# A change to a kernel

A Trainium2 kernel in raw Bass. Each change is traced through the code before it is run; then its result is given, and at the end why.

## The inputs

The reference program's inputs, by name, type and shape:

~~~text
L0_attn_a_x: float32 [8, 512, 512]
L0_attn_a_W_x: float32 [160, 512]
L0_attn_a_W_dt: float32 [512, 128]
L0_attn_a_b_dt: float32 [512]
L0_attn_a_A_log: float32 [512, 16]
L0_attn_a_D_param: float32 [512]
L0_attn_b_Wq: float32 [512, 512]
L0_attn_b_bq: float32 [512]
L0_attn_b_Wk: float32 [128, 512]
L0_attn_b_bk: float32 [128]
L0_attn_b_Wv: float32 [128, 512]
L0_attn_b_bv: float32 [128]
L0_attn_b_Wo: float32 [512, 512]
L0_attn_b_bo: float32 [512]
L0_ffn_gate_w: float32 [64, 512]
L0_ffn_w_gate: float32 [64, 512, 352]
L0_ffn_w_up: float32 [64, 512, 352]
L0_ffn_w_down: float32 [64, 352, 512]
L0_ffn_sw_gate: float32 [512, 704]
L0_ffn_sw_up: float32 [512, 704]
L0_ffn_sw_down: float32 [704, 512]
~~~

## The kernel

This version passes the check below. Parts that the changes do not touch are left out, as marked.

~~~python
from contextlib import ExitStack
import numpy as np
import concourse.bass as bass
from concourse import mybir
FP32 = mybir.dt.float32
BF16 = mybir.dt.bfloat16
I32 = mybir.dt.int32
ALU = mybir.AluOpType
ACT = mybir.ActivationFunctionType
AXIS_X = mybir.AxisListType.X
P = 128
BATCH, SEQ, H = 8, 512, 512
T = BATCH * SEQ
NT = T // P
QT = SEQ // P
HC = H // P
NSTATE, DT_RANK = 16, 128
HEADS, KV_HEADS, HEAD = 16, 4, 32
KV = KV_HEADS * HEAD
REP = HEADS // KV_HEADS
# ... lines 21 to 33 left out
NG = 2
Y_BANKS, DA_BANKS, S_BANKS = (0, 1), (2, 3, 4), [5, 6, 7]
# ... lines 36 to 40 left out
SC = (SHARED + P - 1) // P
LAST_S = SHARED - (SC - 1) * P
OUT = 3
# ... lines 44 to 49 left out
NXA, NSC = 3, 6
DIRECT = (6, 5)
RING_W, RING_X, RING_Y = (5, 4), (3, 2), (4, 2)
BESIDE_SCAN = 7
class Signal:
    def __init__(self, prog, name, keys, by=1, shared=False):
        self.shared = shared
        self.sem = prog.ctx.enter_context(prog.nc.semaphore(name))
        self.name, self.by, self.keys, self.sent = name, by, list(keys), 0
# ... lines 59 to 61 left out
    def up(self, *key):
        assert self.shared or self.keys[self.sent:self.sent + 1] == [key], (self.name, key, self.sent)
        self.sent += 1
        return self.sem, self.by
class Ring:
# ... lines 67 to 69 left out
        self.made = Signal(prog, name + "_made", products)
# ... lines 71 to 77 left out
    def before(self, *key):
        i = self.index[key] - len(self.banks)
        return self.products[i] if i >= 0 else None
class Queue:
    def __init__(self, engine):
        self.engine, self.past = engine, {}
    def wait_ge(self, signal, *key):
        value = signal.value[key]
        if self.past.get(signal.name, 0) < value:
            self.past[signal.name] = value
            self.engine.wait_ge(signal.sem, value)
    def wait_bank(self, ring, *key):
        before = ring.before(*key)
        if before is not None:
            self.wait_ge(ring.taken(*before), *before)
# ... lines 93 to 95 left out
    def cut(self, shape, dt=FP32):
# ... lines 97 to 162 left out
def scan_plan():
    plan = [("x_in", 0), ("scan_w",)]
    for step in prepare_steps(0):
# ... lines 166 to 168 left out
    coming, beside = iter(()), iter(())
# ... lines 170 to 178 left out
    for k in range(NSTEP + 2):
        if k + 1 < NSTEP:
            plan += [("feed", k + 1)]
        if k < NSTEP:
# ... lines 183 to 186 left out
            if k % STEPS == 8 and b + 1 < BATCH:
                coming = prepare_steps(b + 1)
# ... lines 189 to 230 left out
def rest_plan(m, fronted, done, early):
    nw, nx = RING_W[m], RING_X[m]
    ahead = nw - 2
    plan = [("route_w", m)]
# ... lines 235 to 250 left out
        for step in front_steps(m, q):
# ... lines 252 to 258 left out
        for step in front(0):
            plan += step
    for q in range(BATCH):
        coming = list(front(fronts[q])) if q < len(fronts) else []
        plan += [("route0", m, q)]
        for step in coming[:3]:
# ... lines 265 to 267 left out
        for step in coming[3:]:
# ... lines 269 to 281 left out
    for p in range(NPAIR + 1):
# ... lines 283 to 291 left out
            if p + 1 < NPAIR:
                plan += [("xturn", m, p + 1)]
            plan += spend(len(units) - left * (NPAIR - 1 - p) // NPAIR)
            if p + 1 + nx < NPAIR:
                plan += [("gather", m, p + 1 + nx)]
        if p > 0:
# ... lines 298 to 348 stand in the diff
        self.signals = []
        base = ctx.enter_context(nc.sbuf_tensor("arena", [P, ARENA], FP32))
        self.bank = [ctx.enter_context(nc.psum_tensor(f"bank{i}", [P, BANK], FP32)) for i in range(8)]
        scan, done = scan_plan()
        first = rest_plan(0, BESIDE_SCAN, done, (1, 0, 1))
        second = rest_plan(1, 0, [], (3, 3, 1))
        stages = [scan, first, attention_plan(), second]
        self.plan = [("constants",)]
        for i, stage in enumerate(stages):
            self.plan += stage + [("barrier", i)]
        self.memory(Arena(base))
        self.semaphores(stages)
    def memory(self, sb):
# ... lines 362 to 365 left out
        self.turned = [sb.cut([HC, BANK]) for _ in range(2)]
        self.ff_xnT = [{q: self.turned[q % 2] for q in range(BESIDE_SCAN)}, {}]
        after = sb.at
# ... lines 369 to 405 left out
        self.dtx = [sb.cut([HC, SEQ]) for _ in range(2)]
# ... lines 407 to 438 left out
    def attention_memory(self, sb):
        self.wq, self.wk, self.wv = sb.cut([HC, H]), sb.cut([HC, KV]), sb.cut([HC, KV])
        self.wo = sb.cut([HC, H])
# ... lines 442 to 448 left out
        self.vv = [sb.cut([QT, KV]) for _ in range(2)]
        self.sc = [sb.cut([SEQ]) for _ in range(NSC)]
        self.pr = [sb.cut([KV_HEADS, COLS]) for _ in range(2)]
        self.prT = sb.cut([KV_HEADS, COLS])
        self.nb, self.den, self.rden = (sb.cut([2, KV_HEADS]) for _ in range(3))
        self.yT = sb.cut([REP, SEQ])
        self.a_work = self.norm_work(sb)
    def keys(self, *kinds, parts=None):
        found = [i[1:] for i in self.plan if i[0] in kinds]
        return found if parts is None else [(*k, p) for k in found for p in parts]
    def counter(self, name, *kinds, parts=None, by=1, where=None):
        keys = self.keys(*kinds, parts=parts)
        return Signal(self, name, [k for k in keys if where is None or where(*k)], by)
    def semaphores(self, stages):
        sig = self.counter
        made_by = {"turn": "turn", "bc": "bc", "dtr": "dtr", "dt": "dt", "gate": "gate", "sg": "sg", "su": "su",
                   "sd": "sd", "fold": "fold", "merge": "merge", "lists": "lists", "xturn": "xturn", "down": "down", "proj": "proj",
                   "values": "values", "pflip": "pflip", "weigh": "weigh", "wo": "wo"}
        taken_by = {"turned": ("turn", "act"), "bc_out": ("bc", "act"), "dtr_out": ("dtr", "act"),
# ... lines 468 to 475 stand in the diff
            products, takes = [], []
            for kind, *key in stage:
                if kind in made_by:
# ... lines 479 to 485 stand in the diff
            self.rings.append(Ring(self, f"ring{i}", banks[i], products, takes))
        self.stage_done = Signal(self, "stage_done", [(i, n) for i in range(4) for n in range(5)], shared=True)
        self.consts_set = Signal(self, "consts_set", [(i,) for i in range(2)])
        self.summed_up = sig("stats_made", "stats")
        self.varied = sig("varied", "stats")
        self.lifted = sig("var_lifted", "rstd")
        self.rooted = sig("rooted", "rstd", where=lambda n: self.applier(n) == "act")
# ... lines 493 to 499 stand in the diff
        self.bc_stored = sig("bc_stored", "bc_out", by=16)
        self.soft_exp, self.soft_ln = sig("soft_exp", "soft_exp"), sig("soft_ln", "soft_ln")
        self.dt_ready, self.dtx_ready = sig("dt_ready", "dt_sum"), sig("dtx_ready", "dtx")
        self.bc_in = [sig(f"bc_in{r}", "bc_in", by=16, where=lambda n, r=r: n % NBC == r) for r in range(NBC)]
        self.decayed, self.scanned = sig("decayed", "scan", parts=range(NG)), sig("scanned", "scan", parts=range(NG))
        self.fed = sig("fed", "feed")
        self.weighted = {"pool": sig("weighted_pool", "weigh_c"), "dve": sig("weighted_dve", "scan")}
        self.y_summed = sig("y_summed", "sum")
        self.x1_added = sig("x1_added", "x1")
        self.x1_stored = [sig(f"x1_stored{s}", "x1", by=16, where=lambda b, c, s=s: c == HC - 1 and b % 2 == s)
                          for s in range(2)]
        self.gate_w = sig("gate_w", "ff_w", by=16)
        self.shared_w = sig("shared_w", "ff_w", parts=range(4), by=16)
        self.xn_out = sig("xn_out", "xn_out", by=16)
        self.y_copied = sig("y_copied", "xn_out", by=16, where=lambda m, q: q >= DIRECT[m])
        self.xt_in = [sig(f"xt_in{s}", "xt_in", by=16, where=lambda m, q, s=s: q % 2 == s) for s in range(2)]
        self.so_in = [sig(f"so_in{s}", "fetch", by=16,
                          where=lambda m, q, t, s=s: q < DIRECT[m] and (q * QT + t) % OUT == s) for s in range(OUT)]
        self.so_stored = [sig(f"so_out{s}", "so", by=16,
                              where=lambda m, q, t, s=s: q < DIRECT[m] and (q * QT + t) % OUT == s)
# ... lines 520 to 527 left out
        steps = ("max", "less", "inv", "score", "top", "six", "marked", "mask")
        self.routed = Signal(self, "routed", [(m, q, s) for m, q in self.keys("route0") for s in steps])
        self.score_exp = sig("score_exp", "route0")
        self.score_out = [sig(f"score_out{s}", "route1", by=16, where=lambda m, q, s=s: q % 2 == s) for s in range(2)]
# ... lines 532 to 534 left out
        self.xe_in = [sig(f"xe_in{s}", "gather", by=16, where=lambda m, p, s=s: p % RING_X[m] == s) for s in range(3)]
        self.up_in = [sig(f"up_in{r}", "w_up", parts=range(2), by=16,
                          where=lambda m, e, i, r=r: e % RING_W[m] == r) for r in range(5)]
        self.down_in = [sig(f"down_in{r}", "w_down", parts=range(2), by=16,
                            where=lambda m, e, i, r=r: e % RING_W[m] == r) for r in range(5)]
        self.gate_made, self.up_made = sig("gate_made", "up"), sig("up_made", "up")
        self.gated, self.hidden = sig("gated", "up"), sig("hidden", "up")
        self.flipped, self.hid_turned = sig("flipped", "flip"), sig("hid_turned", "flip")
        self.scaled = sig("scaled", "give", where=lambda m, k, half: half == 0)
        self.xa_in = [sig(f"xa_in{s}", "xa_in", by=16, where=lambda b, s=s: b % NXA == s) for s in range(NXA)]
        self.attn_w = sig("attn_w", "attn_w", parts=range(9), by=16)
        self.amask_set = sig("amask_set", "attn_w", parts=range(2))
        self.biased = sig("biased", "bias")
# ... lines 548 to 554 stand in the diff
            return self.xin[n[1] % 2], self.s_xn, self.s_work
        if n[0] == "A":
            return self.xa[n[1] % NXA], self.a_xn, self.a_work
        _, m, q = n
        if m == 0 and q < BESIDE_SCAN:
# ... lines 560 to 565 stand in the diff
    def ring_of(self, n):
        if n[0] == "S" or n[0] == "F" and n[1] == 0 and n[2] < BESIDE_SCAN:
            return self.rings[0]
        return self.rings[2 if n[0] == "A" else 1 if n[1] == 0 else 3]
    def turned_to(self, n, c):
        if n[0] == "S":
            return self.s_xnT[n[1] % 2][:, c, :]
# ... lines 573 to 575 left out
    def ring_with(self, *key):
        return next(r for r in self.rings if key in r.index)
    def da_bank(self, k, n):
        return DA_BANKS[(k * NG + n) % len(DA_BANKS)]
    def norm_before(self, n):
        mine = [k for k, in self.keys("apply") if self.norm(k)[1] is self.norm(n)[1]]
        i = mine.index(n)
        return mine[i - 1] if i else None
def tensor_engine(p, eng):
    nc, bank, PE = p.nc, p.bank, Queue(eng)
    def constants():
        PE.wait_ge(p.consts_set, 1)
    def barrier(i):
        eng.drain().then_inc(*p.stage_done.up(i, 0))
        PE.wait_ge(p.stage_done, i, 4)
    def turn(n, c):
        ring = p.ring_of(n)
        out, xn = bank[ring.bank("turn", n, c)], p.norm(n)[1]
        PE.wait_bank(ring, "turn", n, c)
        PE.wait_ge(p.normed(n), n)
# ... lines 596 to 600 left out
        i.then_inc(*ring.made.up("turn", n, c))
    def project(b, key, cols, n):
        ring, s = p.rings[0], b % 2
        out = bank[ring.bank(*key)]
        PE.wait_bank(ring, *key)
        PE.wait_ge(ring.taken_by["act"], "turn", ("S", b), HC - 1)
        PE.wait_ge(p.scan_w, 3)
        for c in range(HC):
            i = nc.tensor.matmul(out[0:n, :], p.wx[:, c, cols], p.s_xnT[s][:, c, :], start=c == 0, stop=c == HC - 1)
        i.then_inc(*ring.made.up(*key))
# ... lines 611 to 620 left out
    def y_sum(k):
# ... lines 622 to 631 left out
        for n, by in enumerate(("pool", "dve")):
            PE.wait_ge(p.weighted[by], k)
# ... lines 634 to 637 left out
    def gate(m, q):
# ... lines 639 to 644 left out
        PE.wait_ge(ring.taken_by["act"], "turn", f, HC - 1)
# ... lines 646 to 650 left out
    def shared_gate(m, q, j):
        ring, f = p.ring_with("sg", m, q, j), p.ff[m]
        xnT = p.ff_xnT[m][q]
        turned = p.ring_of(("F", m, q))
        PE.wait_ge(p.shared_w, m, 3)
        PE.wait_ge(turned.taken_by["act"], "turn", ("F", m, q), HC - 1)
# ... lines 657 to 687 left out
        up = p.ring_with("su", m, q, SC - 1)
# ... lines 689 to 694 left out
    def fold(m, i):
# ... lines 696 to 698 left out
        PE.wait_ge(p.routed, m, 2 * i + 1, "mask")
        for h in range(2):
            for t in range(QT):
                x = nc.tensor.matmul(out[h * E:(h + 1) * E, t * P:(t + 1) * P], f["mask"][h][:, t, :], p.ident,
                                     start=True, stop=True)
# ... lines 704 to 736 left out
        for w, made in ((0, p.gate_made), (1, p.up_made)):
# ... lines 738 to 767 left out
    def attn_project(b, r):
        ring = p.rings[2]
        out = bank[ring.bank("proj", b, r)]
        PE.wait_bank(ring, "proj", b, r)
        PE.wait_ge(p.attn_w, 8)
        PE.wait_ge(ring.taken_by["act"], "turn", ("A", b), HC - 1)
# ... lines 774 to 776 left out
        i.then_inc(*ring.made.up("proj", b, r))
    def attn_values(b):
        ring = p.rings[2]
        out = bank[ring.bank("values", b)]
        PE.wait_bank(ring, "values", b)
# ... lines 782 to 785 left out
        i.then_inc(*ring.made.up("values", b))
    def score(k):
# ... lines 788 to 790 left out
        PE.wait_ge(p.rings[2].taken_by["dve"], "values", b)
        if k > 0:
            PE.wait_ge(p.masked, k - 1, KV_HEADS - 1)
# ... lines 794 to 797 left out
    def probs_flip(n, c, j):
        ring = p.rings[2]
        out = bank[ring.bank("pflip", n, c, j)]
        PE.wait_bank(ring, "pflip", n, c, j)
# ... lines 802 to 808 left out
        i.then_inc(*ring.made.up("pflip", n, c, j))
    def weigh(n):
        ring, b = p.rings[2], n // REP
        out = bank[ring.bank("weigh", n)]
        PE.wait_bank(ring, "weigh", n)
        PE.wait_ge(ring.taken_by["act"], "pflip", n, KV_HEADS - 1, 2)
        PE.wait_ge(ring.taken_by["dve"], "pflip", n, KV_HEADS - 1, 1)
# ... lines 816 to 820 left out
        i.then_inc(*ring.made.up("weigh", n))
    def attn_out(b, t):
        ring = p.rings[2]
        out = bank[ring.bank("wo", b, t)]
        PE.wait_ge(ring.taken_by["act"], "weigh", b * REP + REP - 1)
        PE.wait_bank(ring, "wo", b, t)
# ... lines 827 to 829 left out
        i.then_inc(*ring.made.up("wo", b, t))
    work = {"constants": constants, "barrier": barrier, "turn": turn, "bc": bc, "dtr": dtr, "dt": dt, "sum": y_sum,
# ... lines 832 to 835 left out
        if kind in work:
            work[kind](*key)
def vector_engine(p, eng):
    nc, bank, V = p.nc, p.bank, Queue(eng)
    def constants():
        V.wait_ge(p.consts_set, 1)
    def barrier(i):
        eng.drain().then_inc(*p.stage_done.up(i, 1))
        V.wait_ge(p.stage_done, i, 4)
    def stats(n):
        x, _, (st, mv, _, _) = p.norm(n)
        if n[0] == "S":
            V.wait_ge(p.x_in[n[1] % 2], n[1])
        elif n[0] == "A":
            V.wait_ge(p.xa_in[n[1] % NXA], n[1])
# ... lines 851 to 861 left out
    def apply(n):
        if p.applier(n) != "dve":
            return
        x, xn, (_, mv, rstd, _) = p.norm(n)
        before = p.norm_before(n)
        if before is not None:
            ring = p.ring_of(before)
            V.wait_ge(ring.made, "turn", before, HC - 1)
            if before[0] == "F":
                V.wait_ge(p.xn_out, before[1], before[2])
        V.wait_ge(p.rstd_made, n)
        for t in range(QT):
            i = nc.vector.tensor_scalar(xn[:, t, :], x[:, t, :], mv[:, t, 0:1], rstd[:, t:t + 1],
                                        ALU.subtract, ALU.mult)
        i.then_inc(*p.normed(n).up(n))
# ... lines 877 to 886 left out
    def scan(k):
# ... lines 888 to 891 left out
        for n in range(NG):
            V.wait_ge(p.decayed, k, n)
            nc.vector.tensor_tensor_scan(out=banks[n][:, :] if n else h[:, n, :], data0=banks[n][:, :], data1=h[:, n, :],
                                         initial=0.0, op0=ALU.mult, op1=ALU.add).then_inc(*p.scanned.up(k, n))
        V.wait_ge(p.bc_in[k // 2 % NBC], k // 2)
        V.wait_ge(p.scanned, k, NG - 1)
        nc.vector.tensor_tensor(out=h[:, NG - 1, :], in0=banks[NG - 1][:, :], in1=p.bc[k // 2 % NBC][:, 1, NG - 1, :],
                                op=ALU.mult).then_inc(*p.weighted["dve"].up(k))
# ... lines 900 to 905 left out
    def hidden(m, q, j):
# ... lines 907 to 914 left out
        nc.vector.tensor_tensor(out=f["shT"][rows, j, :], in0=f["ssg"][rows, :],
                                in1=bank[ring.bank("su", m, q, j)][rows, :],
                                op=ALU.mult).then_inc(*ring.taken_by["dve"].up("su", m, q, j))
# ... lines 918 to 935 left out
    def route0(m, q):
# ... lines 937 to 943 left out
        nc.vector.tensor_scalar(f["less"], f["less"], -1.0, None, ALU.mult).then_inc(*p.routed.up(m, q, "less"))
    def route1(m, q):
        f, s = p.ff[m], q % 2
        score, marked = f["score"][s], f["marked"]
# ... lines 948 to 951 left out
        nc.vector.tensor_tensor(out=own, in0=own, in1=over(f["inv"], 2, E),
                                op=ALU.mult).then_inc(*p.routed.up(m, q, "score"))
        V.wait_ge(p.routed, m, q, "score")
# ... lines 955 to 967 left out
        nc.vector.tensor_scalar(f["mask"][s], marked[:, :, 0:E], -2.0, None,
                                ALU.is_equal).then_inc(*p.routed.up(m, q, "mask"))
# ... lines 970 to 978 left out
    def fold(m, i):
        ring, f = p.rings[1 + 2 * m], p.ff[m]
        V.wait_ge(ring.made, "fold", m, i)
        nc.vector.scalar_tensor_tensor(out=f["code"], in0=f["rank"], scalar=float(-2 * SEQ * i),
                                       in1=bank[ring.bank("fold", m, i)][:, :], op0=ALU.add,
                                       op1=ALU.mult).then_inc(*ring.taken_by["dve"].up("fold", m, i))
        V.wait_ge(ring.taken_by["dve"], "fold", m, i)
        pick((m, i), f["code"], f["list"][:, i * CAP:(i + 1) * CAP])
    def merge(m):
        ring, f = p.rings[1 + 2 * m], p.ff[m]
        V.wait_ge(ring.made, "merge", m)
        nc.vector.tensor_copy(f["list"][0:E, NQP * CAP:], bank[ring.bank("merge", m)][0:E, 0:NQP * CAP]).then_inc(
# ... lines 991 to 995 left out
        nc.vector.scalar_tensor_tensor(out=empty, in0=slot, scalar=0.0, in1=f["count"][0:E, :], op0=ALU.is_equal,
                                       op1=ALU.mult).then_inc(*p.slotted.up(m, 0))
        V.wait_ge(p.slotted, m, 0)
        nc.vector.tensor_tensor(out=tok, in0=empty, in1=slot, op=ALU.subtract).then_inc(*p.slotted.up(m, 1))
# ... lines 1000 to 1019 left out
    def expert_hidden(m, k):
# ... lines 1021 to 1025 left out
        nc.vector.tensor_tensor(out=f["hid"], in0=f["sg"], in1=bank[2][:, 0:INTER],
                                op=ALU.mult).then_inc(*p.hidden.up(m, k))
    def attn_w():
        V.wait_ge(p.amask_set, 1)
    def projected(b, r):
        ring = p.rings[2]
        V.wait_ge(ring.made, "proj", b, r)
        V.wait_ge(p.attn_w, 8)
        if b >= 2:
            V.wait_ge(ring.made, "weigh", (b - 1) * REP - 1)
        nc.vector.scalar_tensor_tensor(out=p.qT[b % 2][:, r, :] if r < REP else p.kT[b % 2],
                                       in0=bank[ring.bank("proj", b, r)][:, :],
                                       scalar=p.bq[:, r:r + 1] if r < REP else p.bk[:, 0:1], in1=p.rope,
                                       op0=ALU.add, op1=ALU.mult).then_inc(*ring.taken_by["dve"].up("proj", b, r))
    def valued(b):
        ring = p.rings[2]
        V.wait_ge(ring.made, "values", b)
        nc.vector.tensor_tensor(out=p.vv[b % 2],
                                in0=bank[ring.bank("values", b)][:, :].rearrange("p (t k) -> p t k", t=QT),
                                in1=over(p.bv, 1, QT), op=ALU.add).then_inc(*ring.taken_by["dve"].up("values", b))
    def masked(k, c):
# ... lines 1047 to 1049 left out
        if i >= NSC:
            V.wait_ge(p.exped, *divmod(i - NSC, KV_HEADS))
        nc.vector.tensor_tensor_reduce(out=p.sc[i % NSC][:, 0:width], in0=bank[c][:, 0:width],
                                       in1=p.amask[:, SEQ - width:], scale=-SCALE, scalar=3e38, op0=ALU.add,
                                       op1=ALU.min,
                                       accum_out=p.nb[:, k % 2, c:c + 1]).then_inc(*p.masked.up(k, c))
    def divide(k):
        V.wait_ge(p.exped, k, KV_HEADS - 1)
# ... lines 1058 to 1060 left out
    def probs_flipped(n, c, j):
# ... lines 1062 to 1064 left out
        V.wait_ge(ring.made, "pflip", n, c, j)
        if n > 0:
            V.wait_ge(ring.made, "weigh", n - 1)
        first, width = TURNED_AT[1], (QT - 1) * P
        nc.vector.tensor_copy(p.prT[:, c, first:first + width],
                              bank[ring.bank("pflip", n, c, j)][:, 0:width]).then_inc(
                                  *ring.taken_by["dve"].up("pflip", n, c, j))
    def x3(b, t):
        ring, x = p.rings[2], p.xa[b % NXA]
        V.wait_ge(p.biased, b)
        V.wait_ge(ring.made, "wo", b, t)
        nc.vector.tensor_tensor(out=x[:, t, :], in0=x[:, t, :], in1=bank[ring.bank("wo", b, t)][:, :],
                                op=ALU.add).then_inc(*ring.taken_by["dve"].up("wo", b, t))
    work = {"constants": constants, "barrier": barrier, "stats": stats, "apply": apply, "decay_w": decay_w,
# ... lines 1079 to 1085 stand in the diff
def scalar_engine(p, eng):
    nc, bank, A = p.nc, p.bank, Queue(eng)
    def constants():
        A.wait_ge(p.consts_set, 1)
    def barrier(i):
        eng.drain().then_inc(*p.stage_done.up(i, 2))
        A.wait_ge(p.stage_done, i, 4)
    def apply(n):
        if p.applier(n) != "act":
            return
        x, xn, (_, _, rstd, shift) = p.norm(n)
        before = p.norm_before(n)
        if before is not None:
            A.wait_ge(p.ring_of(before).made, "turn", before, HC - 1)
            if before[0] == "F":
                A.wait_ge(p.xn_out, before[1], before[2])
        A.wait_ge(p.rstd_made, n)
        for t in range(QT):
            i = nc.scalar.activation(xn[:, t, :], x[:, t, :], ACT.Identity, bias=shift[:, t:t + 1],
                                     scale=rstd[:, t:t + 1])
        i.then_inc(*p.normed(n).up(n))
    def turned(n, c):
        ring = p.ring_of(n)
        A.wait_ge(ring.made, "turn", n, c)
# ... lines 1110 to 1113 left out
        if n[0] == "A" and n[1] > 0:
            A.wait_ge(ring.made, "values", n[1] - 1)
        nc.scalar.copy(p.turned_to(n, c), bank[ring.bank("turn", n, c)][:, :]).then_inc(
# ... lines 1117 to 1130 left out
    def dt_out(b, c):
# ... lines 1132 to 1138 left out
        nc.scalar.activation(p.dt[s][:, c, :], out[:, :], ACT.Relu,
                             bias=p.par[:, c, 0:1]).then_inc(*ring.taken_by["act"].up("dt", b, c))
# ... lines 1141 to 1144 left out
    def soft_ln(b, h):
        soft = halves(p.dtx[b % 2], h)
        A.wait_ge(p.soft_exp, b, 1)
        nc.scalar.activation(soft, soft, ACT.Ln, bias=1.0).then_inc(*p.soft_ln.up(b, h))
# ... lines 1149 to 1151 left out
    def decay(k):
# ... lines 1153 to 1155 left out
        for n in range(NG):
            before, last = divmod(k * NG + n - len(DA_BANKS), NG)
            if before >= 0 and last:
                A.wait_ge(p.weighted["dve"], before)
            elif before >= 0:
                A.wait_ge(p.scanned, before, last)
# ... lines 1162 to 1172 left out
    def silu(m, q, j):
# ... lines 1174 to 1176 left out
        if (q, j) != (0, 0):
            before = ("su", m, q, j - 1) if j else ("su", m, q - 1, SC - 1)
            A.wait_ge(p.ring_with(*before).taken_by["dve"], *before)
        nc.scalar.activation(f["ssg"][P - n:, :], bank[ring.bank("sg", m, q, j)][0:n, :],
                             ACT.Silu).then_inc(*ring.taken_by["act"].up("sg", m, q, j))
    def route0(m, q):
# ... lines 1183 to 1186 left out
        for t in range(QT):
            i = nc.scalar.activation(f["score"][s][:, t, 0:E], f["logits"][q % len(f["logits"])][:, t, :], ACT.Exp,
                                     bias=f["less"][:, t:t + 1], accum_out=f["sum"][:, t:t + 1])
# ... lines 1190 to 1211 left out
        if half:
            i.then_inc(*ring.taken_by["act"].up("down", m, k))
        else:
            i.then_inc(*p.scaled.up(m, k, half))
    def exped(k, c):
        n, t = k // QT, QT - 1 - k % QT
        width, i = (t + 1) * P, k * KV_HEADS + c
        A.wait_ge(p.masked, k, c)
        if n >= 2:
            A.wait_ge(p.rings[2].made, "pflip", n - 2, c, 2)
        if k >= 2:
            A.wait_ge(p.divided, k - 2)
        nc.scalar.activation(p.pr[n % 2][:, c, OFFSET[t]:OFFSET[t] + width], p.sc[i % NSC][:, 0:width], ACT.Exp,
                             scale=-1.0, bias=p.nb[:, k % 2, c:c + 1],
                             accum_out=p.den[:, k % 2, c:c + 1]).then_inc(*p.exped.up(k, c))
    def probs_flipped(n, c, j):
        if j == 1:
            return
        ring = p.rings[2]
        A.wait_ge(ring.made, "pflip", n, c, j)
        if n > 0:
            A.wait_ge(ring.made, "weigh", n - 1)
        first, width = TURNED_AT[FLIPS[j][0]], sum((QT - kb) * P for kb in FLIPS[j])
        nc.scalar.copy(p.prT[:, c, first:first + width], bank[ring.bank("pflip", n, c, j)][:, 0:width]).then_inc(
            *ring.taken_by["act"].up("pflip", n, c, j))
    def weighed(n):
        ring = p.rings[2]
        A.wait_ge(ring.made, "weigh", n)
        if n >= REP:
            A.wait_ge(ring.made, "wo", n // REP - 1, QT - 1)
        nc.scalar.copy(p.yT[:, n % REP, :], bank[ring.bank("weigh", n)][:, :]).then_inc(
            *ring.taken_by["act"].up("weigh", n))
# ... lines 1244 to 1250 stand in the diff
def pool_engine(p, eng):
    nc, G = p.nc, Queue(eng)
    def constants():
        nc.gpsimd.memset(p.half, -0.5)
        nc.gpsimd.memset(p.ident, 0.0).then_inc(*p.consts_set.up(0))
        G.wait_ge(p.consts_set, 0)
        nc.gpsimd.affine_select(out=p.ident, in_=p.ident, compare_op=ALU.not_equal, fill=1.0, base=0,
                                pattern=[[-1, P]], channel_multiplier=1).then_inc(*p.consts_set.up(1))
        G.wait_ge(p.consts_set, 1)
    def barrier(i):
        if p.adds and i in (1, 3):
            mine = [k for k in p.adds if k[1] == i // 2]
            G.wait_ge(p.added, mine[-1])
        eng.drain().then_inc(*p.stage_done.up(i, 3))
        G.wait_ge(p.stage_done, i, 4)
    def rstd(n):
        _, _, (_, mv, out, shift) = p.norm(n)
        G.wait_ge(p.varied, n)
        if p.applier(n) == "act":
            nc.gpsimd.tensor_scalar(shift, mv[:, :, 0], -1.0, None, ALU.mult)
        nc.gpsimd.tensor_scalar(out, mv[:, :, 1], EPS, None, ALU.add).then_inc(*p.lifted.up(n))
        G.wait_ge(p.lifted, n)
        i = nc.gpsimd.tensor_tensor(out=out, in0=out, in1=p.half[:, 0:QT], op=ALU.pow)
        if p.applier(n) == "act":
            i.then_inc(*p.rooted.up(n))
# ... lines 1276 to 1281 stand in the diff
        nc.gpsimd.tensor_tensor(out=halves(p.dtx[s], h), in0=halves(p.dt[s], h), in1=halves(p.s_xnT[s], h),
                                op=ALU.mult).then_inc(*p.dtx_ready.up(b, h))
    def feed(k):
        b, c, g = step_of(k)
        G.wait_ge(p.dtx_ready, b, 1)
        G.wait_ge(p.bc_in[k // 2 % NBC], k // 2)
        if k >= HB:
            G.wait_ge(p.y_summed, k - HB)
        nc.gpsimd.tensor_tensor(out=p.hb[k % HB], in0=over(p.dtx[b % 2][:, c, :], 1, NG), in1=p.bc[k // 2 % NBC][:, 0],
                                op=ALU.mult).then_inc(*p.fed.up(k))
    def weigh_c(k):
        h = p.hb[k % HB][:, 0, :]
        G.wait_ge(p.scanned, k, 0)
        nc.gpsimd.tensor_tensor(out=h, in0=h, in1=p.bc[k // 2 % NBC][:, 1, 0, :], op=ALU.mult).then_inc(
            *p.weighted["pool"].up(k))
    def route_w(m):
        f = p.ff[m]
        for tile in f["score"]:
# ... lines 1300 to 1307 left out
        G.wait_ge(p.route_set, m, 0)
        nc.gpsimd.iota(f["rank"][E:2 * E, :], pattern=[[-1, SEQ]], base=T - SEQ, channel_multiplier=0,
                       allow_small_or_imprecise_dtypes=True).then_inc(*p.route_set.up(m, 1))
        G.wait_ge(p.route_set, m, 1)
    def add_rows(key, m, rows, ids):
        i = p.add_order[key]
        if i > 0:
            G.wait_ge(p.added, p.adds[i - 1])
# ... lines 1316 to 1319 left out
    def shared_sum(m, q, t):
# ... lines 1321 to 1323 left out
        G.wait_ge(ring.taken_by["dve"], "sd", m, q, t)
        G.wait_ge(p.y_copied, m, q)
        add_rows(("so", m, q, t), m, f["so"][i % OUT], f["ids"][:, i:i + 1])
    def turnover(m):
        f = p.ff[m]
        G.wait_ge(p.rings[1 + 2 * m].taken_by["dve"], "lists", m)
        G.wait_ge(p.pads_out, m, 1)
        G.wait_ge(p.xn_out, m, BATCH - 1)
        for s in range(2):
            G.wait_ge(p.score_out[s], m, BATCH - 2 + s)
        if DIRECT[m] < BATCH:
            G.wait_ge(p.y_copied, m, BATCH - 1)
        for s in range(OUT):
            mine = [k for k in p.so_stored[s].keys if k[0] == m]
            G.wait_ge(p.so_stored[s], *mine[-1])
    def gather(m, k):
        f, s = p.ff[m], k % RING_X[m]
        if k >= RING_X[m]:
            G.wait_ge(p.rings[1 + 2 * m].taken_by["dve"], "xturn", m, k - RING_X[m])
# ... lines 1343 to 1346 left out
    def give(m, k, half):
        e, f = 2 * k + half, p.ff[m]
        if half:
            G.wait_ge(p.rings[1 + 2 * m].taken_by["act"], "down", m, k)
        else:
            G.wait_ge(p.scaled, m, k, half)
        add_rows(("give", m, k, half), m, f["ye"][e % RING_Y[m]][0:CAP, :], f["tok1"][0:CAP, e:e + 1])
    def attn_w():
        nc.gpsimd.memset(p.amask, 0.0).then_inc(*p.amask_set.up(0))
        G.wait_ge(p.amask_set, 0)
        nc.gpsimd.affine_select(out=p.amask[:, SEQ - P:], in_=p.amask[:, SEQ - P:], compare_op=ALU.is_ge, fill=NEG,
                                base=0, pattern=[[-1, P]], channel_multiplier=1).then_inc(*p.amask_set.up(1))
    def bias(b):
        x = p.xa[b % NXA]
        G.wait_ge(p.normed(("A", b)), ("A", b))
        G.wait_ge(p.attn_w, 8)
        nc.gpsimd.tensor_tensor(out=x, in0=x, in1=over(p.bo, 1, QT), op=ALU.add).then_inc(*p.biased.up(b))
    def divide(k):
        n, t = k // QT, QT - 1 - k % QT
        width = (t + 1) * P
        own = p.pr[n % 2][:, :, OFFSET[t]:OFFSET[t] + width]
# ... lines 1368 to 1374 stand in the diff
        if kind in work:
            work[kind](*key)
def sync_engine(p, eng):
    nc, d, SP = p.nc, p.d, Queue(eng)
    x_v = d["x"].rearrange("(n p) h -> p n h", p=P)
    x1_v = d["x1"].rearrange("(n p) h -> p n h", p=P)
    x3_v = d["x3"].rearrange("(n p) h -> p n h", p=P)
    xn_v = d["xn"][0:T, 0:H].rearrange("(n p) h -> p n h", p=P)
    score_v = d["xn"][0:T, H:].rearrange("(n p) e -> p n e", p=P)
    y_v = [d[n][0:T, :].rearrange("(n p) h -> p n h", p=P) for n in ("y", "out")]
    before = [x1_v, x3_v]
    def tokens(view, b):
        return view[:, b * QT:(b + 1) * QT, :]
    def constants():
        SP.wait_ge(p.consts_set, 1)
    def barrier(i):
        if i == 0:
            for s in range(2):
                SP.wait_ge(p.x1_stored[s], BATCH - 2 + s, HC - 1)
            SP.wait_ge(p.xn_out, 0, BESIDE_SCAN - 1)
        if i in (1, 3):
# ... lines 1396 to 1399 left out
            SP.wait_ge(p.xn_out, m, BATCH - 1)
            SP.wait_ge(p.pads_out, m, 1)
            if DIRECT[m] < BATCH:
                SP.wait_ge(p.y_copied, m, BATCH - 1)
            SP.wait_ge(p.added, [k for k in p.adds if k[1] == m][-1])
        if i == 2:
            for b in range(BATCH - NXA, BATCH):
                SP.wait_ge(p.x3_stored[b % NXA], b, QT - 1)
        eng.drain().then_inc(*p.stage_done.up(i, 4))
        SP.wait_ge(p.stage_done, i, 4)
    def x_in(b):
        s = b % 2
        if b >= 2:
            SP.wait_ge(p.x1_stored[s], b - 2, HC - 1)
            if b - 2 < BESIDE_SCAN:
                SP.wait_ge(p.normed(("F", 0, b - 2)), ("F", 0, b - 2))
# ... lines 1416 to 1448 left out
    def xn_out(m, q):
        x, xn, _ = p.norm(("F", m, q))
# ... lines 1451 to 1456 left out
        SP.wait_ge(p.normed(("F", m, q)), ("F", m, q))
        nc.sync.dma_start(tokens(xn_v, q), xn).then_inc(*p.xn_out.up(m, q))
    def fetch(m, q, t):
# ... lines 1460 to 1467 left out
        nc.sync.dma_start(p.ff[m]["so"][s], d["x3" if m else "x1"][i * P:(i + 1) * P, :]).then_inc(
# ... lines 1469 to 1476 left out
    def xt_in(m, q):
        s = q % 2
        if q >= 2 and (m, q - 2) in p.xt_in[s].value:
            SP.wait_ge(p.normed(("F", m, q - 2)), ("F", m, q - 2))
            if q - 2 >= DIRECT[m]:
                SP.wait_ge(p.y_copied, m, q - 2)
        nc.sync.dma_start(p.ff[m]["xt"][s], tokens(before[m], q)).then_inc(*p.xt_in[s].up(m, q))
    def pads(m):
        f = p.ff[m]
        SP.wait_ge(p.route_set, m, 1)
        nc.sync.dma_start(d["xn"][T:T + CAP, :], f["zero"][0:CAP, :]).then_inc(*p.pads_out.up(m, 0))
# ... lines 1488 to 1505 left out
    def route1(m, q):
        SP.wait_ge(p.routed, m, q, "score")
        nc.sync.dma_start(tokens(score_v, q), p.ff[m]["score"][q % 2][:, :, 0:E]).then_inc(*p.score_out[q % 2].up(m, q))
    def turnover(m):
        SP.wait_ge(p.rings[1 + 2 * m].taken_by["dve"], "lists", m)
        SP.wait_ge(p.pads_out, m, 1)
        SP.wait_ge(p.xn_out, m, BATCH - 1)
        for s in range(2):
            SP.wait_ge(p.score_out[s], m, BATCH - 2 + s)
        if DIRECT[m] < BATCH:
            SP.wait_ge(p.y_copied, m, BATCH - 1)
    def xa_in(b):
        if b >= NXA:
            SP.wait_ge(p.x3_stored[b % NXA], b - NXA, QT - 1)
        nc.sync.dma_start(p.xa[b % NXA], tokens(y_v[0], b)).then_inc(*p.xa_in[b % NXA].up(b))
    def attn_w():
        blocks = "(c p) n -> p c n"
        nc.sync.dma_start(p.wq, d["wqT"].rearrange(blocks, p=P)).then_inc(*p.attn_w.up(0))
        nc.sync.dma_start(p.wk, d["wkT"].rearrange(blocks, p=P)).then_inc(*p.attn_w.up(1))
        nc.sync.dma_start(p.wv, d["wvT"].rearrange(blocks, p=P)).then_inc(*p.attn_w.up(2))
        nc.sync.dma_start(p.wo, d["woT"].rearrange(blocks, p=P)).then_inc(*p.attn_w.up(3))
        nc.sync.dma_start(p.bq, d["bq"]).then_inc(*p.attn_w.up(4))
        nc.sync.dma_start(p.bk, d["bk"]).then_inc(*p.attn_w.up(5))
        nc.sync.dma_start(p.bv, d["bv"].partition_broadcast(P)).then_inc(*p.attn_w.up(6))
        nc.sync.dma_start(p.bo, d["bo"].partition_broadcast(P)).then_inc(*p.attn_w.up(7))
        nc.sync.dma_start(p.rope, d["rope"]).then_inc(*p.attn_w.up(8))
    def x3(b, t):
        if t == QT - 1:
            SP.wait_ge(p.rings[2].taken_by["dve"], "wo", b, t)
            nc.sync.dma_start(tokens(x3_v, b), p.xa[b % NXA]).then_inc(*p.x3_stored[b % NXA].up(b, t))
# ... lines 1536 to 1542 stand in the diff
def build(nc, dram):
    with ExitStack() as ctx:
        p = Program(nc, ctx, dram)
        block = ctx.enter_context(nc.Block())
        @block.tensor
        def _(eng):
            tensor_engine(p, eng)
        @block.vector
        def _(eng):
            vector_engine(p, eng)
        @block.scalar
        def _(eng):
            scalar_engine(p, eng)
        @block.gpsimd
        def _(eng):
            pool_engine(p, eng)
        @block.sync
        def _(eng):
# ... lines 1561 to 1603 left out
~~~

## The check

Each version is built for the chip and then run in the instruction-level simulator with its race detector on. The run must end, and the outputs must be finite and agree with the reference within bounds. A version can fail by a data race, a semaphore race, a deadlock, NaN or inf, wrong values, a read of memory that it has not written, or a refusal by the build. The simulator fills memory that was never written with NaN and refuses most reads of bytes that still belong to an earlier tile.

## Change 1, to the kernel above

~~~diff
--- before.py
+++ after.py
@@ -298,51 +298,57 @@
             plan += [("give", m, p - 1, 1)]
     assert not units
     return plan
+def project_steps(b):
+    a = ("A", b)
+    yield [("stats", a)], []
+    yield [("rstd", a)], []
+    yield [("apply", a), ("bias", b)], []
+    for c in range(HC):
+        yield [("turn", a, c)], [("turned", a, c)]
+    for r in range(REP + 1):
+        yield [("proj", b, r)], [("projected", b, r)]
+    yield [("values", b)], [("valued", b)]
+def out_steps(b):
+    for t in range(QT):
+        yield [("wo", b, t)], [("x3", b, t)]
 def attention_plan():
     plan = [("xa_in", 0), ("attn_w",)]
-    def project(b):
-        a = ("A", b)
-        yield [("stats", a)]
-        yield [("rstd", a)]
-        yield [("apply", a), ("bias", b)]
-        yield []
-        for c in range(HC):
-            yield [("turn", a, c)]
-            yield [("turned", a, c)]
-        for r in range(REP + 1):
-            yield [("proj", b, r)]
-            yield [("projected", b, r)]
-        yield [("values", b)]
-        yield [("valued", b)]
-    for step in project(0):
-        plan += step
-    quads = BATCH * REP
-    nsteps = quads * QT
-    coming = iter(())
-    lag = 5
-    for k in range(nsteps + lag + 1):
-        m = k - lag - 1
-        if m >= 0 and m % QT == QT - 1:
-            plan += [("weigh", m // QT)]
+    for makes, takes in project_steps(0):
+        plan += makes + takes
+    nsteps, lag = BATCH * REP * QT, 5
+    coming, outs, pending = iter(()), iter(()), []
+    for k in range(nsteps + lag + 2 + QT + 1):
         if k < nsteps:
-            b = k // (QT * REP)
+            plan += [("score", k)]
+            b = k // (REP * QT)
             if k % (REP * QT) == 1 and b + 1 < BATCH:
                 plan += [("xa_in", b + 1)]
-                coming = project(b + 1)
-        plan += next(coming, []) + next(coming, [])
+                coming = project_steps(b + 1)
+        plan += [i for i in pending if by_act(i)]
         if k < nsteps:
-            plan += [("score", k)]
-        flips = list(range(3)) if 0 <= k - lag < nsteps else []
-        for c in range(KV_HEADS):
-            if flips:
-                plan += [("pflip", (k - lag) // QT, (k - lag) % QT, flips.pop(0))]
-            if k < nsteps:
-                plan += [("mask", k, c)]
-            if c == 0 and 0 < k <= nsteps:
-                plan += [("divide", k - 1)]
-        if m >= 0 and m % (REP * QT) == REP * QT - 1:
-            plan += [("wo", m // (REP * QT), t) for t in range(QT)]
+            plan += [("mask", k, c) for c in range(KV_HEADS)]
+        if 0 < k <= nsteps:
+            plan += [("divide", k - 1)]
+        plan += [i for i in pending if not by_act(i)]
+        pending = []
+        m = k - lag
+        if 0 <= m < nsteps:
+            plan += [("pflip", m // QT, m % QT, j) for j in range(3)]
+            pending += [("pcopy", m // QT, m % QT, j) for j in range(3)]
+        for steps in (coming, outs):
+            makes, takes = next(steps, ([], []))
+            plan += makes
+            pending += takes
+        if m > 0 and m % QT == 0 and m <= nsteps:
+            n = m // QT - 1
+            plan += [("weigh", n)]
+            pending += [("weighed", n)]
+            if n % REP == REP - 1:
+                outs = out_steps(n // REP)
+    assert not pending
     return plan
+def by_act(item):
+    return item[0] in ("turned", "weighed") or item[0] == "pcopy" and item[3] != 1
 class Program:
     def __init__(self, nc, ctx, dram):
         self.nc, self.ctx, self.d = nc, ctx, dram
@@ -468,8 +474,8 @@
                     "dt_out": ("dt", "act"), "logit": ("gate", "act"), "silu": ("sg", "act"), "hid": ("su", "dve"),
                     "so": ("sd", "dve"), "fold": ("fold", "dve"), "merge": ("merge", "dve"), "lists": ("lists", "dve"),
                     "xturn": ("xturn", "dve"),
-                    "projected": ("proj", "dve"), "valued": ("values", "dve"), "weigh": ("weigh", "act"),
-                    "wo": ("wo", "dve")}
+                    "projected": ("proj", "dve"), "valued": ("values", "dve"), "weighed": ("weigh", "act"),
+                    "x3": ("wo", "dve")}
         banks = (S_BANKS, [0, 4, 5, 6, 7], [4, 5, 6, 7], [0, 4, 5, 6, 7])
         self.rings = []
         for i, stage in enumerate(stages):
@@ -479,7 +485,7 @@
                     products.append((made_by[kind], *key))
                 if kind in taken_by:
                     takes.append(((taken_by[kind][0], *key), taken_by[kind][1]))
-                elif kind == "pflip":
+                elif kind == "pcopy":
                     takes.append((("pflip", *key), "dve" if key[2] == 1 else "act"))
                 elif kind == "give" and key[2]:
                     takes.append((("down", *key[:2]), "act"))
@@ -493,7 +499,7 @@
         self.rstd_made = sig("rstd_made", "rstd")
         norms = [n for n, in self.keys("apply")]
         self.normed_by = {e: Signal(self, "normed_" + e, [(n,) for n in norms if self.applier(n) == e])
-                          for e in ("act", "dve")}
+                          for e in ("act", "dve", "pool")}
         self.x_in = [sig(f"x_in{s}", "x_in", by=16, where=lambda b, s=s: b % 2 == s) for s in range(2)]
         self.scan_w = sig("scan_w", "scan_w", parts=range(4), by=16)
         self.decay_exp, self.decay_set = sig("decay_exp", "decay_w"), sig("decay_set", "decay_w")
@@ -548,7 +554,7 @@
         self.scored = sig("scored", "score", parts=range(KV_HEADS))
         self.masked, self.exped = sig("masked", "mask"), sig("exped", "mask")
         self.inverted, self.divided = sig("inverted", "divide"), sig("divided", "divide")
-        self.x3_stored = [sig(f"x3_stored{s}", "wo", by=16, where=lambda b, t, s=s: t == QT - 1 and b % NXA == s)
+        self.x3_stored = [sig(f"x3_stored{s}", "x3", by=16, where=lambda b, t, s=s: t == QT - 1 and b % NXA == s)
                           for s in range(NXA)]
     def norm(self, n):
         if n[0] == "S":
@@ -560,6 +566,8 @@
             return self.xin[q % 2], self.s_xn, self.ff[0]["work"]
         return self.ff[m]["xt"][q % 2], self.ff[m]["xn"], self.ff[m]["work"]
     def applier(self, n):
+        if n[0] == "A":
+            return "pool"
         return "act" if n[0] == "S" or n[0] == "F" and n[1] == 0 and n[2] < BESIDE_SCAN else "dve"
     def normed(self, n):
         return self.normed_by[self.applier(n)]
@@ -1079,7 +1087,7 @@
             "dt_sum": dt_sum, "scan": scan, "x1": x1, "hid": hidden, "so": shared_out,
             "route0": route0, "route1": route1, "fold": fold, "merge": merge, "lists": lists,
             "xturn": x_turned, "up": expert_hidden, "attn_w": attn_w, "projected": projected, "valued": valued,
-            "mask": masked, "divide": divide, "pflip": probs_flipped, "wo": x3}
+            "mask": masked, "divide": divide, "pcopy": probs_flipped, "x3": x3}
     for kind, *key in p.plan:
         if kind in work:
             work[kind](*key)
@@ -1244,7 +1252,7 @@
     work = {"constants": constants, "barrier": barrier, "apply": apply, "turned": turned, "bc_out": bc_out, "dtr_out": dtr_out,
             "dt_out": dt_out, "soft_exp": soft_exp, "soft_ln": soft_ln, "decay_w": decay_w, "scan": decay,
             "logit": logit, "silu": silu, "route0": route0, "up": expert_gate, "flip": flipped, "give": give,
-            "mask": exped, "pflip": probs_flipped, "weigh": weighed}
+            "mask": exped, "pcopy": probs_flipped, "weighed": weighed}
     for kind, *key in p.plan:
         if kind in work:
             work[kind](*key)
@@ -1276,6 +1284,18 @@
             G.wait_ge(p.rooted, n)
             i = nc.gpsimd.tensor_tensor(out=shift, in0=shift, in1=out, op=ALU.mult)
         i.then_inc(*p.rstd_made.up(n))
+    def apply(n):
+        if p.applier(n) != "pool":
+            return
+        x, xn, (_, mv, rstd, _) = p.norm(n)
+        before = p.norm_before(n)
+        if before is not None:
+            G.wait_ge(p.ring_of(before).made, "turn", before, HC - 1)
+        G.wait_ge(p.rstd_made, n)
+        for t in range(QT):
+            i = nc.gpsimd.tensor_scalar(xn[:, t, :], x[:, t, :], mv[:, t, 0:1], rstd[:, t:t + 1],
+                                        ALU.subtract, ALU.mult)
+        i.then_inc(*p.normed(n).up(n))
     def dtx(b, h):
         s = b % 2
         G.wait_ge(p.dt_ready, b, h)
@@ -1368,7 +1388,7 @@
         G.wait_ge(p.inverted, k)
         nc.gpsimd.tensor_tensor(out=own, in0=own, in1=over(p.rden[:, k % 2, :], 2, width),
                                 op=ALU.mult).then_inc(*p.divided.up(k))
-    work = {"constants": constants, "barrier": barrier, "rstd": rstd, "dtx": dtx, "feed": feed, "weigh_c": weigh_c, "route_w": route_w,
+    work = {"constants": constants, "barrier": barrier, "rstd": rstd, "apply": apply, "dtx": dtx, "feed": feed, "weigh_c": weigh_c, "route_w": route_w,
             "so": shared_sum, "turnover": turnover, "gather": gather, "give": give,
             "attn_w": attn_w, "bias": bias, "divide": divide}
     for kind, *key in p.plan:
@@ -1536,7 +1556,7 @@
     work = {"constants": constants, "barrier": barrier, "x_in": x_in, "scan_w": scan_w, "ff_w": ff_w,
             "bc_out": bc_out, "bc_in": bc_in, "x1": x1, "xn_out": xn_out, "fetch": fetch, "so": so, "xt_in": xt_in,
             "pads": pads, "w_up": w_up, "w_down": w_down, "route1": route1, "turnover": turnover, "xa_in": xa_in,
-            "attn_w": attn_w, "wo": x3}
+            "attn_w": attn_w, "x3": x3}
     for kind, *key in p.plan:
         if kind in work:
             work[kind](*key)
~~~

### Trace

1. The hunks in order.
- `attention_plan` is rewritten. Makes and takes become separate items, takes go through `pending` into the next trip, and `wo` is spread over trips by `out_steps`.
- `taken_by` gets `weighed` and `x3`, and the `pflip` take becomes `pcopy`. These set the order of ring 2's products and takes.
- `normed_by` gains "pool".
- `x3_stored` is keyed on `x3`.
- `applier` returns "pool" for A.
- The work tables of Vector, Scalar and Sync are renamed to match.
- Pool gains `apply` and its table entry. It touches `xn`, `x`, `mv` and `rstd` of the attention norm.

2. Loop constants. HC = 4, REP = 4, QT = 4, KV_HEADS = 4, BATCH = 8, so nsteps = 128 and lag = 5. The loop runs k = 0 .. 127+5+2+5 = 139. `project_steps` yields by index: 0 stats, 1 rstd, 2 apply and bias, 3-6 turn, 7-11 proj r = 0..4, 12 values. Each of 3-12 makes one ring product.

3. Names. `by_act` picks `turned`, `weighed` and `pcopy` with j != 1. `ring.made` and each `taken_by` are asserted in plan order by `up`. Products go into the plan in the order in which PE runs them. Takes of one engine keep their relative order when `pending` is split. `weighed` goes to ACT, `x3` goes to DVE and also to Sync, and `x3_stored` sends at t == QT-1 with keys filtered to the same t. The counts agree.

4. Pool's `apply`. Are its operands legal? `x`, `xn`, `mv` and `rstd` are SBUF cuts, so no PSUM is touched. The two [P,1] scalars are both FP32 by the default of `cut`. `G.wait_ge(p.rstd_made, n)` orders it behind the pow, including across Pool cores. Overwriting `xn` waits for `turn` of the previous norm at HC-1. `bias` writes x after `G.wait_ge(p.normed(("A", b)), ("A", b))`. PE's `turn` waits on `p.normed(n)`, which now resolves to the pool signal. For A the applier is not "act", so `shift` is not needed. The reuse of `mv` by the next `stats` rests partly on lines 851-861, which are left out; but `apply` of b precedes turn, proj and `projected` of b, and DVE has waited for those before it reaches `stats` of b+1. That closes it.

5. Buffers over batches. `projected` for b = 2 writes `qT[0]` behind `V.wait_ge(ring.made, "weigh", 3)`, and that weigh is issued after all scores of batch 0 (k up to 15). `vv[b % 2]`: values of b = 2 sits at k = 29, and weigh 3, the last reader of batch 0, at k = 21. PE order plus the wait on `made` "values" covers it. `xa_in(3)` at k = 33 waits for `x3_stored[0]` of (0, 3), whose `x3` lies in trip 26. No fault here.

6. Ring depth. Ring 2 has `[4, 5, 6, 7]`, four banks, and `before` gives the product four places earlier. PE runs `PE.wait_bank(ring, ...)` before each product. Takes now come one trip later than makes. How many products does one trip make? Three pflips, one from `coming`, one from `outs`, and one weigh: up to six. So from the fifth on, a product waits for a take belonging to its own trip. Which takes can finish while PE stands still there?

7. Small trips first. k = 5, m = 0: pflip(0,0,0..2), and `coming` (set at k = 1 for b = 1) is at index 4, a turn. That is four products. `m > 0` is false, so there is no weigh. k = 6, 7, 8 (m = 1, 2, 3): pflips plus turn(5), turn(6), proj(7), four products each. Every product waits for one of the trip before, whose takes are placed after `score(k)` of this trip, which PE has already issued. These trips run.

8. k = 9, m = 4. `coming` is at index 9-1 = 8, giving ("proj", 1, 1). `outs` is empty. `m % QT == 0` and m > 0, so n = 0 and weigh(0) is added. PE's products in order are pflip(1,0,0), pflip(1,0,1), pflip(1,0,2), proj(1,1), weigh(0). The fifth, weigh(0), is four places behind pflip(1,0,0), and both use the same bank. `PE.wait_bank(ring, "weigh", n)` therefore waits for `taken` of pflip(1,0,0), taken by "act" since j = 0.

9. Who takes pflip(1,0,0)? ACT, with `pcopy(1,0,0)` in trip 10. Its code is `A.wait_ge(ring.made, "pflip", n, c, j)` and then `if n > 0: A.wait_ge(ring.made, "weigh", n - 1)`. With n = 1 this is made of weigh(0). The wait protects `prT`, which weigh(0) still has to read. So weigh(0) on PE waits for the copy of pflip(1,0,0), and that copy waits for weigh(0) to be made. This is a cycle of two waits.

10. Can `Queue.wait_ge` skip either one? It skips only when an earlier wait on that signal had at least this value. On ACT, `ring.made` was last waited for at a product of trip 8, below weigh(0)'s place. On PE, the act count of pflip(1,0,0) is newer than anything waited for: weigh(0)'s other waits name pflip(0,3,·), earlier. Nobody else increments `made` or `taken_by["act"]`. Neither wait can be skipped or met by another increment. The inner `taken` lies in lines 71-77, left out, but `Ring` records the take as (key, "act") by the printed `pcopy` rule.

11. Does the old order differ at this spot? There weigh was planned at the head of a trip, before that trip's pflips, so no pflip of the next n preceded it in the ring. The new order puts `pflip` of n+1 before weigh(n), and the `coming` product fills the fourth bank.

12. A second spot: k = 25 makes six products, pflip(5,0,0..2), proj(2,1), wo(0,3), weigh(4). weigh(4) then needs pflip(5,0,1) taken by DVE, and that is planned after mask(26), whose score PE has not issued. This would block too, but it is never reached.

13. Weighing. No race was found before k = 9, the values are never completed, and the new Pool operands are legal. The circular wait at weigh(0) depends on no timing, so it holds on every schedule. The forecast is that attention stops in trip 9 with PE and ACT waiting on each other, and the other engines queue behind them.

Verdict before the run: it deadlocks (chance of passing: 3 in 100).

### Result

The version deadlocked.

~~~text
DeadlockException: Deadlock detected!
simulate(): machine quiescent with 59 timeline(s) still parked — deadlock:
  core 0 I-14257: parked on SemWait { wait: SyncWait { sync_type: semaphore, id: 192, ant_name: Some("scored"), wait_mode: sem_ge_imm, wait_value: Some(41), wait_reg: None }, receive_overhead_ns: 7 }
  core 0 I-19314: parked on SemWait { wait: SyncWait { sync_type: semaphore, id: 106, ant_name: Some("ring2_made"), wait_mode: sem_ge_imm, wait_value: Some(32), wait_reg: None }, receive_overhead_ns: 8 }
  core 0 I-23369: parked on SemWait { wait: SyncWait { sync_type: semaphore, id: 195, ant_name: Some("inverted"), wait_mode: sem_ge_imm, wait_value: Some(10), wait_reg: None }, receive_overhead_ns: 35 }
[cut]
~~~

## Trying a fix

Step 9 found it: `ring2_made` 32 is weigh(0), which ACT awaits. `scored` 41, (10, 0), stops Vector and `inverted` 10, (9), stops Pool behind it; the message is cut there. The repair must plan weigh(n) before pflip(n+1), which moves the sixth products of step 12 too.

~~~diff
--- before.py
+++ after.py
@@ -333,4 +333,10 @@
         pending = []
         m = k - lag
+        if m > 0 and m % QT == 0 and m <= nsteps:
+            n = m // QT - 1
+            plan += [("weigh", n)]
+            pending += [("weighed", n)]
+            if n % REP == REP - 1:
+                outs = out_steps(n // REP)
         if 0 <= m < nsteps:
             plan += [("pflip", m // QT, m % QT, j) for j in range(3)]
@@ -340,10 +346,4 @@
             plan += makes
             pending += takes
-        if m > 0 and m % QT == 0 and m <= nsteps:
-            n = m // QT - 1
-            plan += [("weigh", n)]
-            pending += [("weighed", n)]
-            if n % REP == REP - 1:
-                outs = out_steps(n // REP)
     assert not pending
     return plan
~~~

A fifth product now waits for weigh or pflip j = 0, a sixth for pflip j = 0; ACT takes these before the next masks, so neither needs the unissued score. `wo` starts in the weigh trip: wo(0,3) falls in trip 24, before weigh(4) in 25, so `weighed(4)` closes no new cycle. The last takes fall in trip 137 of 139. The main risk is a wait in left-out lines or a race the deadlock hid; it looks small. Chance of passing: 88 in 100.

The patched version passed the check.

The check passed, so the patched order removes the cycle and no later fault shows in the simulator; the patched version was not run on a chip. It cures the fault. It gives up the overlap of the next head group's first flips with the wait before `weigh`, and wo(b,0) now waits for `weighed` of a product of its own trip. The printed loop shows no other place to mend.

## Why change 1 failed

A product may not wait for a take that waits for that product. The rule comes from the code: `PE.wait_bank` on one side, the copy's wait that guards `prT` on the other. Before the change, weigh(n) stood at the head of its trip, ahead of the flips of n + 1. A chip would hang too, because both waits are real semaphore waits in the program.

The trace in hindsight. The forecast of a deadlock was right, and steps 8 and 9 decided it.

Step 7, "Every product waits for one of the trip before", is false for k = 5: its three pflips wait for products of batch 0's projection. Those trips still run.

Step 10, "last waited for at a product of trip 8", is false: the same copy has just waited for pflip(1,0,0), product 28 of trip 9. That is still below weigh(0)'s place.

Step 12 is right that k = 25 would block and that weigh(4) needs pflip(5,0,1) taken, but it passes over two nearer spots with the cycle of k = 9: k = 13, with three pflips, values(1) and weigh(1), and k = 21, with three pflips, a turn and weigh(3). At k = 25 PE would stop one product before weigh(4), at wo(0,3), which needs pflip(5,0,0) copied, and that copy waits for weigh(4). None of these spots was reached in the failing run, and the patched version has none of them.

Steps 4 and 10 leaned partly on left-out lines.

To carry over. When a plan delays takes by a trip and reorders products on a bank ring, number the products of each crowded trip. For each one that reuses a bank filled in the same trip, check that neither the take it needs nor anything planned ahead of that take on its engine waits, directly or through another engine, for that product or for work that the producing engine issues after it.
